# A change to a kernel

A Trainium2 kernel in raw Bass. Each change is traced through the code before it is run; then its result is given, and at the end why.

## The kernel

This version passes the check below. Parts that the changes do not touch are left out, as marked.

~~~python
from contextlib import ExitStack
import numpy as np
import concourse.bass as bass
from concourse import mybir
F32 = mybir.dt.float32
F32R = mybir.dt.float32r
BF16 = mybir.dt.bfloat16
U8 = mybir.dt.uint8
U32 = mybir.dt.uint32
I32 = mybir.dt.int32
ALU = mybir.AluOpType
ACT = mybir.ActivationFunctionType
AXX = mybir.AxisListType.X
P = 128
BATCH, T, D, H, HID, CTX = 2, 1024, 256, 16, 1024, 77
# ... lines 16 to 19 left out
NP = H // 2
NG = H // 4
SLOT = 64
# ... lines 23 to 26 left out
CHUNK = 512
NC = T // CHUNK
SCALE = DH ** -0.5
EPS = 1e-5
NEG = -3.0e38
# ... lines 32 to 37 left out
UNITS = [(hh, qt, half) for qt in range(NT) for half in range(1 + qt // 4) for hh in (1, 0)]
NU = len(UNITS)
STEPS = [(g, c, kb) for g in range(NG) for c in range(NC) for kb in range(4 * c + 4)]
LAST = len(STEPS)
# ... lines 42 to 73 left out
ROUND_AT = {r: n for n, r in enumerate(ROUNDS)}
# ... lines 75 to 83 left out
XROUND_AT = {r: n for n, r in enumerate(XROUNDS)}
# ... lines 85 to 89 left out
PER = dict(
    x_t_in=16, ctx_in=80, x_in=16, rows_in0=64 * NG, rows_in1=64 * NG, xrows_in0=64 * NG, xrows_in1=64 * NG,
    filled=3, qk_mm=NT, v_mm=NT, rope_mul=3 * NT, rope_add=NT, v_evac=NT,
    ctx_mm=2, ctx_add=2, ctx_stage=3, ctx_turn=2, ctx_evac=4,
    stage_hi=2 * NP, stage_lo=2 * NP, round_mm=len(ROUNDS), turn_evac=4 * NP, rows_evac=NP, y_norm=4 * NG,
    max_mm=NU * NP, max_red=NU * NP, max_op=3 * NP, score_mm=4 * LAST, exp_done=4 * LAST,
# ... lines 96 to 128 left out
SLOT_AT = {slot: n for n, slot in enumerate(SLOTS)}
# ... lines 130 to 149 left out
for _c, _layers, _a, _b, _burst, _split in PLAN:
    _a, _b = SLOT_AT[_a], SLOT_AT[_b]
    _work = [(n, i) for n, (c, layer, m) in enumerate(GROUPS) if c == _c and layer in _layers
             for i in range(16 if layer in ("h1", "h2", "w3") else 4)]
    for _j, (n, i) in enumerate(_work):
# ... lines 155 to 161 left out
        for _m in range(KH):
            F_SPLIT[SLOT_AT[_split] + _m // 2].append((_c, _layers[0], _m))
for _n, (_c, _layer, _m) in enumerate(GROUPS):
    if _layer == "w2":
        F_SPLIT[F_DONE[_n] + 1].append((_c, "gate", _m))
F_AFTER = [[n for n in range(len(GROUPS)) if F_DONE[n] == k - 1] for k in range(END_SLOT)]
F_FINISH = [[n for n in range(len(GROUPS)) if F_DONE[n] == k - 2 and GROUPS[n][1] == "w3"] for k in range(END_SLOT)]
LAYER_NUMBER = {"gate": 0, "w1": 0, "h1": 1, "h2": 2}
RING = 6
def ring_uses(n):
    c, layer, m = GROUPS[n]
    pieces = {"w1": [m // 2], "w2": [m // 2], "h1": [PIECE_H[0] + m], "h2": [PIECE_H[1] + m],
              "w3": [PIECE_W3, PIECE_W3 + 1]}[layer]
    return [PIECES * c + i for i in pieces]
RING_LAST = [max(n for n in range(len(GROUPS)) if r in ring_uses(n)) for r in range(NC * PIECES)]
RING_FILL = [[r for r in range(RING, NC * PIECES) if F_DONE[RING_LAST[r - RING]] + 1 == k] for k in range(END_SLOT)]
def decoder_layer(nc, a):
    with ExitStack() as ctx:
        def sb(name, shape, dt):
            return ctx.enter_context(nc.sbuf_tensor(name, shape, dt))
        w_proj = sb("w_proj", [P, KD, D], F32)
        w_q = sb("w_q", [P, KD, D], F32)
        w_o = sb("w_o", [P, KD, D], F32)
        bias_q = sb("bias_q", [P, D], F32)
        bias_o = sb("bias_o", [P, D], F32)
        scale_w3 = sb("scale_w3", [P, D], F32)
        scales = sb("scales", [P, 4, KH], F32)
        half_scale = sb("half_scale", [P, 2, KH], F32)
# ... lines 190 to 195 stand in the diff
        xmask_t = sb("xmask_t", [P, T], BF16)
        kx_t = sb("kx_t", [P, NP, 2 * CP], F32R)
        vx = sb("vx", [P, VROW], F32)
        low_max = sb("low_max", [P, 1], F32)
        low_any = sb("low_any", [1, 1], I32)
        max_raw = sb("max_raw", [P, 2, 2, 2, NT], F32)
        max_split = sb("max_split", [P, 2, 2, 2, NT], F32R)
        max_rows = sb("max_rows", [32, 2, P], F32R)
        recip = sb("recip", [P, 16], F32)
        stats = [sb(n, [P, 2, 6], F32) for n in ("ln_stats", "o_stats")]
        mean_var = [sb(n, [P, 2, 2], F32) for n in ("ln_mean", "o_mean")]
        var_eps = [sb(n, [P, 2, 1], F32) for n in ("ln_var", "o_var")]
        rstd = [sb(n, [P, 2, 1], F32) for n in ("ln_rstd", "o_rstd")]
        tok0 = sb("tok0", [P, NT, D], F32)
        late = (nc.sbuf_base + 31) // 32 * 32
        tok = [tok0, nc.alloc_sbuf_tensor_at("tok1", [P, NT, D], F32, offset=late)]
        w_qkv = nc.alloc_sbuf_tensor_at("w_qkv", [P, KD, 3 * D], F32, offset=late)
        cos_t = nc.alloc_sbuf_tensor_at("cos_t", [P, NT, DH], F32, offset=late + 6144)
        sin_t = nc.alloc_sbuf_tensor_at("sin_t", [P, NT, DH], F32, offset=late + 6656)
        ARENA = 93184
        arena = [late + 8192, late + 8192 + ARENA]
        def at(q, name, shape, dt, offset):
            return nc.alloc_sbuf_tensor_at(f"{name}_s{q}", shape, dt, offset=arena[q] + offset)
        def both(name, shape, dt, offset):
            return [at(q, name, shape, dt, offset) for q in range(BATCH)]
        O_V, O_QK, O_STAGE, O_T = 0, 9216, 25600, 33792
        O_P = O_T + QKBUF * 8192
        O_Y = O_P + 16384
# ... lines 224 to 226 left out
        stage = [[at(q, f"stage_{n}", [P, NT * 2, 4, DH], F32R, O_STAGE + 4096 * i) for i, n in enumerate("qk")] for q in range(BATCH)]
        turned = [[[at(q, f"{n}_t{b}", [P, T], F32R, O_T + 8192 * b + 4096 * i) for i, n in enumerate("qk")]
                   for b in range(QKBUF)] for q in range(BATCH)]
        x_t = both("x_t", [P, KD, T], F32, O_T + 8192 * (QKBUF - 1))
        prob = [[at(q, f"prob{i}", [P, CHUNK], F32, O_P + 2048 * i) for i in range(8)] for q in range(BATCH)]
        y_sb = both("y_sb", [P, CHUNK], F32, O_Y)
        rope_a = [[at(q, f"rope_a{i}", [P, CHUNK], F32, O_P + 2048 * i) for i in range(2)] for q in range(BATCH)]
        rope_b = [[at(q, f"rope_b{i}", [P, CHUNK], F32, O_P + 4096 + 2048 * i) for i in range(2)] for q in range(BATCH)]
# ... lines 235 to 237 left out
        bias_kv = both("bias_kv", [P, 2, D], F32, O_P + 14336)
# ... lines 239 to 243 left out
        x_hl = [[at(q, f"x_{n}", [P, KD, T], F32R, 8192 * i) for i, n in enumerate(("hi", "lo"))] for q in range(BATCH)]
        resid_f = [[at(q, f"resid_f{i}", [P, D], F32, O_Y + 1024 * i) for i in range(2)] for q in range(BATCH)]
        xmask_u8 = at(0, "xmask_u8", [P, NT, CTX], U8, O_T)
        xmask_t_u8 = at(0, "xmask_t_u8", [CTX, T], U8, O_T + 4096)
        checked = at(1, "checked", [P, PIECES - 1, PW], F32, 0)
        low_bits = at(1, "low_bits", [P, PW], U32, ARENA - 4096)
        raw = [at(0, f"raw{m}", [P, CHUNK], F32, 16384 + 2048 * m) for m in range(KH)]
        hid_f = [at(0, f"hid_f_{n}", [P, KH, CHUNK], F32R, O_T + 16384 * i) for i, n in enumerate(("hi", "lo"))]
        ring_at = [O_P + 4096 * i for i in range(4)] + [O_T + 4 * 8192, O_T + 4 * 8192 + 4096]
        ring = [at(0, f"ring{i}", [P, PW], F32, ring_at[i]) for i in range(RING)]
        home_at = [4096 * i for i in range(4)] + [ring_at[i] for i in (2, 3, 4, 5)] + [16384 + 4096 * i for i in range(4)] + \
                  [O_T + 4096 * i for i in range(8)] + [ring_at[i] for i in (0, 1)]
        home = [at(0, f"home{i}", [P, PW], F32, home_at[i]) for i in range(PIECES)]
        hid = [[at(1, f"hid{b}_{n}", [P, KH, CHUNK], F32R, 25600 + 32768 * b + 16384 * i)
                for i, n in enumerate(("hi", "lo"))] for b in range(2)]
        act_raw = [at(1, f"act_raw{i}", [P, CHUNK], F32, 16384 + 2048 * i) for i in range(3)]
        silu_sb = at(1, "silu_sb", [P, CHUNK], F32, 22528)
        bank = [ctx.enter_context(nc.psum_tensor(f"bank{i}", [P, CHUNK], F32)) for i in range(8)]
        def sem(name):
            return ctx.enter_context(nc.semaphore(name))
        w_in, mask_in, scratch_in = sem("w_in"), sem("mask_in"), sem("scratch_in")
        w_qkv_in, rope_in, check_in, check_last_in = sem("w_qkv_in"), sem("rope_in"), sem("check_in"), sem("check_last_in")
        ring_in = [sem(f"ring_in{i}") for i in range(RING)]
        home_in = [sem(f"home_in{i}") for i in range(4)]
        set_pool, set_dve = sem("set_pool"), sem("set_dve")
        out_done = sem("out_done")
        S = {n: sem(n) for n in PER}
        for n in """check_op flag_mm flag_set f_mm f_evac f_gelu f_gate1 f_gate2 f_hi f_lo
# ... lines 272 to 278 stand in the diff
            minus_half=minus_half, ones=ones, out_done=out_done, prob=prob, qk_tok=qk_tok, qx_t=qx_t, raw=raw, recip=recip,
            resid=resid, resid_f=resid_f, ring=ring, ring_in=ring_in, rope_a=rope_a, rope_b=rope_b, rope_in=rope_in, rstd=rstd,
            scale_w3=scale_w3, scales=scales, scratch_in=scratch_in, set_dve=set_dve, set_pool=set_pool, silu_sb=silu_sb,
            sin_t=sin_t, stage=stage, stats=stats, tok=tok, turned=turned, v_sb=v_sb, var_eps=var_eps, vx=vx, w_in=w_in,
            w_kv=w_kv, w_o=w_o, w_proj=w_proj, w_q=w_q, w_qkv=w_qkv, w_qkv_in=w_qkv_in, x1_t=x1_t, x_hl=x_hl, x_t=x_t,
            x_tok=x_tok, xmask_bias=xmask_bias, xmask_t=xmask_t, xmask_t_u8=xmask_t_u8, xmask_u8=xmask_u8, y_sb=y_sb, y_t=y_t)
        with nc.Block() as block:
            build_layer(block, L, S)
def build_layer(block, L, S):
    a = L["a"]
    bank, ident, tok, turned, stage, prob = (L[k] for k in ("bank", "ident", "tok", "turned", "stage", "prob"))
    x_t, qk_tok, x_tok, v_sb, y_sb, kx_t, vx = (L[k] for k in ("x_t", "qk_tok", "x_tok", "v_sb", "y_sb", "kx_t", "vx"))
    w_kv, ctx_t, kx_tok = L["w_kv"], L["ctx_t"], L["kx_tok"]
    max_raw, max_split, max_rows, recip = L["max_raw"], L["max_split"], L["max_rows"], L["recip"]
    y_t, x1_t, resid, resid_f, qx_t = L["y_t"], L["x1_t"], L["resid"], L["resid_f"], L["qx_t"]
    x_hl, hid, act_raw, silu_sb, scales, half_scale = (L[k] for k in ("x_hl", "hid", "act_raw", "silu_sb", "scales", "half_scale"))
    raw, hid_f, ring, home, ring_in, home_in = (L[k] for k in ("raw", "hid_f", "ring", "home", "ring_in", "home_in"))
    stats, mean_var, var_eps, rstd = L["stats"], L["mean_var"], L["var_eps"], L["rstd"]
    low_bits, low_max, low_any, checked = L["low_bits"], L["low_max"], L["low_any"], L["checked"]
    w_in, out_done, set_pool, set_dve = L["w_in"], L["out_done"], L["set_pool"], L["set_dve"]
    A_BANK, Y, R = [bank[i] for i in A_BANKS], bank[Y_BANK], bank[R_BANK]
    S_BANK = [[bank[i] for i in banks] for banks in S_BANKS]
    def wait(eng, q, name, n):
        eng.wait_ge(S[name], PER[name] * q + n)
    def first_sequence_done(eng):
        wait(eng, 0, "x_lo", NT)
    def round_bank(n, early):
        return Y if n < early and n % 2 else R
    def qkt(q, p, which):
        return turned[q][p % QKBUF][which]
    def unit_bank(q, n):
        return bank[n % SHARED[q]] if n < 2 * NU else A_BANK[n % 2]
    def x_unit_bank(q, n):
        return bank[n % SHARED[q]] if n < XSHARED else A_BANK[n % 2]
# ... lines 313 to 326 left out
    def _(sp):
        def load_tokens(q):
            sp.dma_start(x_t[q][:], a["x_t"][q].rearrange("(k p) t -> p k t", p=P)).then_inc(S["x_t_in"], 16)
        def load_context(q):
            sp.dma_start(ctx_t[q][:], a["ctx_t"][q].rearrange("(k p) t -> p k t", p=P)).then_inc(S["ctx_in"], 16)
            for i, n in enumerate(("w_k", "w_v")):
                sp.dma_start(w_kv[q][:, i], a[n].rearrange("(k p) n -> p k n", p=P)).then_inc(S["ctx_in"], 16)
            for i, n in enumerate(("bk", "bv")):
                sp.dma_start(L["bias_kv"][q][:, i], a[n].rearrange("(o n) -> o n", o=1).to_broadcast([P, D])).then_inc(S["ctx_in"], 16)
        def move_rows(q, p):
            wait(sp, q, "rows_evac", p + 1)
            wait(sp, q, "turn_evac", 4 * p + 4)
            wait(sp, q, "max_mm", NU * (p + 1))
            for hh in range(2):
                for r in range(2):
                    q0 = 16 * hh + 8 * r
                    row = SLOT * hh + MROW + r
                    sp.dma_start(qkt(q, p, 0)[row:row + 1, :].bitcast(F32), max_rows[q0:q0 + 8, p % 2, :].bitcast(F32)).then_inc(S[f"rows_in{p % 2}"], 16)
# ... lines 345 to 352 left out
        def cross_attention(q, s):
# ... lines 354 to 359 left out
            for hh in range(2):
                for r in range(2):
                    q0 = 16 * hh + 8 * r
                    row = SLOT * hh + MROW + r
# ... lines 364 to 381 left out
        for dst, name in ((L["bias_q"], "bq"), (L["bias_o"], "bo"), (L["scale_w3"], "s3")):
            sp.dma_start(dst[:], a[name].rearrange("(o n) -> o n", o=1).to_broadcast([P, D])).then_inc(w_in, 16)
# ... lines 384 to 433 left out
    def _(pe):
        mm = pe.matmul
        def project_qk(q, t):
            if t >= 2:
                wait(pe, q, "rope_mul", 3 * (t - 1))
            for k in range(KD):
                i = mm(bank[QK_BANKS[t % 2]][:], x_t[q][:, k, P * t:P * (t + 1)], L["w_qkv"][:, k, 0:2 * D], start=k == 0, stop=k == KD - 1)
            i.then_inc(S["qk_mm"], 1)
        def project_v(q, t):
            if t >= 2:
                wait(pe, q, "v_evac", t - 1)
            for k in range(KD):
                i = mm(bank[V_BANKS[q][t % 2]][:, 0:D], x_t[q][:, k, P * t:P * (t + 1)], L["w_qkv"][:, k, 2 * D:3 * D], start=k == 0, stop=k == KD - 1)
            i.then_inc(S["v_mm"], 1)
        def project_ctx(q):
            wait(pe, q, "ctx_in", 80)
            for i in range(2):
                for k in range(KD):
                    m = mm(bank[i][0:CTX, 0:D], ctx_t[q][:, k], w_kv[q][:, i, k], start=k == 0, stop=k == KD - 1)
                m.then_inc(S["ctx_mm"], 1)
        def turn_ctx(q, j):
            if j == 0:
                wait(pe, q, "ctx_stage", 3)
            for i in range(4):
                p = 4 * j + i
                pair = stage[q][1][0:CTX, 2 * p:2 * p + 2].rearrange("p h a e -> p (h a e)").bitcast(F32)
                m = pe.transpose(bank[j][:, P * i:P * i + CTX], pair, ident[0:CTX, 0:CTX])
            m.then_inc(S["ctx_turn"], 1)
        def use_round(q, rounds, at, key, prefix):
            n, early = at[key], XEARLY if prefix else EARLY
            if n >= 1 and n >= early:
                pe.wait_ge(*consumer(q, rounds, n - 1, prefix))
            if 2 <= n <= early:
                pe.wait_ge(*consumer(q, rounds, n - 2, prefix))
            return round_bank(n, early)
        def values_bank_free(q, rounds, early, prefix):
            pe.wait_ge(*consumer(q, rounds, early - 1, prefix))
            pe.wait_ge(*consumer(q, rounds, early - 2, prefix))
        def turn(q, p, i):
            if i == 0:
                wait(pe, q, "stage_hi", 2 * (p + 1))
                wait(pe, q, "stage_lo", 2 * (p + 1))
            out = use_round(q, ROUNDS, ROUND_AT, ("turn", p, i), "")
            st = stage[q][i // 2][:].bitcast(F32)
            for j in range(4):
                t = 4 * (i % 2) + j
                m = pe.transpose(out[:, P * j:P * (j + 1)], st[:, 2 * t:2 * t + 2].rearrange("p h a e -> p (h a e)"), ident[:])
            m.then_inc(S["round_mm"], 1)
        def max_unit(q, p, u):
            n = NU * p + u
            if u == 0:
                wait(pe, q, "turn_evac", 4 * (p + 1))
            ahead = SHARED[q] if p < 2 else 2
            if n >= ahead:
                wait(pe, q, "max_red", n - ahead + 1)
# ... lines 489 to 495 stand in the diff
            src = max_split[:, p % 2].rearrange("p h r t -> p (h r t)").bitcast(F32)
            pe.transpose(out[0:32, 0:P], src, ident[:]).then_inc(S["round_mm"], 1)
        def y_turn(q, n):
            wait(pe, q, "y_evac", n + 1)
            use_round(q, ROUNDS, ROUND_AT, ("y", n, 0), "")
            for i in range(4):
                m = pe.transpose(R[:, P * i:P * (i + 1)], y_sb[q][:, P * i:P * (i + 1)], ident[:])
            m.then_inc(S["round_mm"], 1)
        def score_bank_free(q, name, s, j):
            if S_BANKS[q][j] in S_BANKS[q][:j]:
                wait(pe, q, name, 4 * s + j - 1)
            elif s:
                wait(pe, q, name, 4 * (s - 1) + max(i for i in range(4) if S_BANKS[q][i] == S_BANKS[q][j]) + 1)
        def score(q, s, j):
            g, c, kb = STEPS[s]
            if s % NS == 0 and j == 0:
                wait(pe, q, "rows_in0", 64 * (g + 1))
                wait(pe, q, "rows_in1", 64 * (g + 1))
            q0 = max(0, kb - 4 * c) * P
            score_bank_free(q, "exp_done", s, j)
            if s == 0 and j == 0:
                wait(pe, q, "max_red", 2 * NU)
            p, r = 2 * g + j // 2, slice(SLOT * (j % 2), SLOT * (j % 2 + 1))
            mm(S_BANK[q][j][:, 0:CHUNK - q0], qkt(q, p, 1)[r, P * kb:P * (kb + 1)],
               qkt(q, p, 0)[r, CHUNK * c + q0:CHUNK * (c + 1)], start=True, stop=True).then_inc(S["score_mm"], 1)
        def values(q, s):
            g, c, kb = STEPS[s]
            wait(pe, q, "exp_done", 4 * s + 4)
# ... lines 524 to 532 left out
            for j in range(4):
                m = mm(Y[32 * j:32 * (j + 1), q0:CHUNK], v_window(v_sb[q][:, kb], 4 * g + j),
                       prob[q][4 * (s % 2) + j][:, 0:CHUNK - q0], start=kb == 0, stop=kb == 4 * c + 3)
            m.then_inc(S["av_done"], 1)
        def norm_out(q, k, what, t):
# ... lines 538 to 545 left out
            return bank[norm_bank(q, k, what, t)]
        def y_to_features(q, k, t):
            if t == 0:
                wait(pe, q, "xy_norm" if k else "y_norm", 8 if k else 14)
                wait(pe, q, "xmax_red" if k else "max_red", (3 if k else NU) * NP)
# ... lines 551 to 557 left out
        def project_out(q, k, t):
            wait(pe, q, "yt_evac", NT * k + t + 1)
            out = norm_out(q, k, "proj", t)
            for i in range(KD):
                m = mm(out[:, 0:D], y_t[q][t % 2][:, i], L["w_o" if k else "w_proj"][:, i], start=i == 0, stop=i == KD - 1)
# ... lines 563 to 569 left out
        def project_q(q, t):
# ... lines 571 to 574 left out
            for i in range(KD):
                m = mm(out[:, 0:D], x1_t[q][t % 2][:, i], L["w_q"][:, i], start=i == 0, stop=i == KD - 1)
# ... lines 577 to 597 left out
        def x_max(q, p, u):
# ... lines 599 to 607 left out
            mm(out.rearrange("p (t h k) -> p t h k", h=2, k=CP), L["ident_bf"][:], mask, start=True, stop=False)
            for i in range(nt):
                t = t0 + i
                m = mm(out[:, 2 * CP * i:2 * CP * (i + 1)], qx_t[q][p][:, P * t:P * (t + 1)], kx_t[:, p], start=False, stop=i == nt - 1)
# ... lines 612 to 617 left out
        def x_scores(q, s):
# ... lines 619 to 624 left out
            for j in range(4):
                score_bank_free(q, "xexp_done", s, j)
                p, hh = 2 * g + j // 2, j % 2
                r = slice(SLOT * hh, SLOT * (hh + 1))
                mm(S_BANK[q][j][0:CTX, :], kx_t[r, p, CP * hh:CP * hh + CTX],
                   qx_t[q][p][r, CHUNK * c:CHUNK * (c + 1)], start=True, stop=True).then_inc(S["xscore_mm"], 1)
        def x_values(q, s):
# ... lines 632 to 638 left out
            for j in range(4):
                m = mm(Y[32 * j:32 * (j + 1), :], v_window(vx[0:CTX], 4 * g + j),
# ... lines 641 to 660 left out
        def f_product(n, i, exact):
            c, layer, m = GROUPS[n]
            out, last = bank[F_BANKS[n % 2]], 3 if layer in ("w1", "w2") else 15
# ... lines 664 to 673 left out
            if layer in ("w1", "w2"):
                tile = ring[ring_uses(n)[0] % RING]
                o = mm(out[:], view(tile_w12(tile[:], m, int(layer == "w2"), k), True),
                       view(x_hl[0][part][:, k, CHUNK * c:CHUNK * (c + 1)]), start=i == 0, stop=i == last)
            else:
# ... lines 679 to 682 left out
                if layer == "w3":
                    tile = ring[ring_uses(n)[k // 4] % RING]
                    o = mm(out[:, 0:D], view(hid_f[part][:, k, P * m:P * (m + 1)]), view(tile_w3(tile[:], k), True),
                           start=i == 0, stop=i == last)
                else:
                    tile = ring[ring_uses(n)[0] % RING]
                    o = mm(out[:], view(tile_h(tile[:], k), True), view(hid_f[part][:, k]), start=i == 0, stop=i == last)
# ... lines 690 to 711 left out
        def ffn(exact):
# ... lines 713 to 716 left out
            for c in range(NC):
                tokens = slice(CHUNK * c, CHUNK * (c + 1))
                wait(pe, 1, "xt_evac", NT + 4 * (c + 1))
                wait(pe, 1, "x_lo", 4 * (c + 1))
                for m in range(KH):
                    for i in range(2):
# ... lines 723 to 726 left out
                        out = bank[(36 * c + n) % FFN_BANKS]
                        for k in range(KD):
                            for part in range(2):
                                o = mm(out[:], weight(tile_w12(home[m // 2][:], m, i, k)), view(x_hl[1][part][:, k, tokens]),
# ... lines 731 to 734 left out
                for layer in range(2):
                    src = hid[layer]
                    for m in range(KH):
# ... lines 738 to 741 left out
                        out = bank[(36 * c + n) % FFN_BANKS]
                        for k in range(KH):
# ... lines 744 to 746 left out
                            for part in range(2):
                                o = mm(out[:], weight(tile_h(home[PIECE_H[layer] + m][:], k)), view(src[part][:, k]),
                                       start=k + part == 0, stop=(k, part) == (KH - 1, 1))
                        o.then_inc(S["ffn_mm"], 1)
                for i in range(4):
                    n = 32 + i
                    group_free(c, n)
                    out = bank[(36 * c + n) % FFN_BANKS]
                    for k in range(KH):
# ... lines 756 to 758 left out
                        for part in range(2):
                            o = mm(out[:, 0:D], view(hid[0][part][:, k, P * i:P * (i + 1)]), weight(tile_w3(home[PIECE_W3 + k // 4][:], k)),
# ... lines 761 to 797 left out
        def cross_attention(q, s, slot=None, exact=True):
            if s == -XSTAGE:
                wait(pe, q, "q_add", NT)
            if 0 <= s + XTURN < NP:
                x_turn(q, s + XTURN, 0)
            if 0 <= s < XLAST:
                x_scores(q, s)
            if 0 <= s + XTURN < NP:
                x_turn(q, s + XTURN, 1)
            if 0 <= s + XMAX < NP:
                for u in range(3):
                    x_max(q, s + XMAX, u)
            if 0 <= s + XROWS < NP:
                x_rows(q, s + XROWS)
            f_products(slot, exact)
            if 0 <= s - 1 < XLAST:
                x_values(q, s - 1)
            if 0 <= s - 2 < XLAST:
                x_y_turn(q, s - 2)
            norm_products(q, 1, s, ("yt", "proj", "xt"))
        def second_sequence(exact):
            for k, (stage_name, s) in enumerate(SLOTS):
                if stage_name == "Q":
                    projections(1, s, k, exact)
                if stage_name == "S":
                    attention(1, s, k, exact)
                if stage_name == "X":
                    cross_attention(1, s, k, exact)
# ... lines 826 to 832 stand in the diff
        for t in range(NT + V_LAG):
            projections(0, t)
        pe.wait_ge(w_in, 16 * 7)
        for s in range(FIRST_STEP, S_END):
            attention(0, s)
        pe.wait_ge(S["check_op"], PIECES + 3)
        wait(pe, 0, "q_add", NT)
        mm(S_BANK[0][3][0:1, 0:1], low_max[:], L["ones"][:], start=True, stop=True).then_inc(S["flag_mm"], 1)
        for s in range(-XSTAGE, XNORM + NT + 4):
            if s == -XMAX:
                pe.wait_ge(S["flag_set"], 1)
            cross_attention(0, s)
        first_sequence_done(pe)
        wait(pe, 1, "x_t_in", 16)
        with pe.register("low_bits_any") as found:
            pe.reg_load(found, low_any[0:1, 0:1])
            with pe.If_eq(found, 0):
                second_sequence(exact=True)
            with pe.If_ne(found, 0):
                second_sequence(exact=False)
    @block.scalar
    def _(act):
        def evac_round(q, rounds, at, key, prefix, out, name, rows=P, columns=CHUNK):
            wait(act, q, prefix + "round_mm", at[key] + 1)
            src = round_bank(at[key], XEARLY if prefix else EARLY)[0:rows, 0:columns]
            act.activation(out, src, ACT.Copy).then_inc(S[prefix + name], 1)
        def v_evac(q, t):
            wait(act, q, "v_mm", t + 1)
            if t == 0:
                wait(act, q, "filled", 3)
            act.activation(v_sb[q][:, t, 0:H * VW].rearrange("p (h w) -> p h w", w=VW)[:, :, 0:DH],
                           bank[V_BANKS[q][t % 2]][:, 0:D].rearrange("p (h e) -> p h e", e=DH), ACT.Copy).then_inc(S["v_evac"], 1)
        def ctx_evac(q, j):
            wait(act, q, "ctx_turn", j + 1)
            for hh in range(2):
                r = slice(SLOT * hh, SLOT * (hh + 1))
                act.activation(kx_t[r, 4 * j:4 * j + 4, CP * hh:CP * hh + CTX],
                               bank[j][r].rearrange("p (q k) -> p q k", k=P)[:, :, 0:CTX], ACT.Copy).then_inc(S["ctx_evac"], 1)
        def turn_evac(q, p, i):
            if p >= QKBUF:
                wait(act, q, "score_mm", 4 * NS * ((p - QKBUF) // 2 + 1))
            c = CHUNK * (i % 2)
            evac_round(q, ROUNDS, ROUND_AT, ("turn", p, i), "", qkt(q, p, i // 2)[:, c:c + CHUNK], "turn_evac")
# ... lines 876 to 879 left out
        def exps(q, s, heads):
            g, c, kb = STEPS[s]
            n = CHUNK - max(0, kb - 4 * c) * P
# ... lines 883 to 887 left out
        def yt_evac(q, k, t):
# ... lines 889 to 894 left out
            act.activation(y_t[q][t % 2][:], bank[norm_bank(q, k, "yt", t)][:, 0:D].rearrange("p (k n) -> p k n", k=KD), ACT.Copy).then_inc(S["yt_evac"], 1)
        def xt_evac(q, k, t):
# ... lines 897 to 900 left out
            act.activation(out, bank[norm_bank(q, k, "xt", t)][:, 0:D].rearrange("p (k n) -> p k n", k=KD), ACT.Copy).then_inc(S["xt_evac"], 1)
# ... lines 902 to 913 left out
        def f_work(slot):
            for n in F_AFTER[slot]:
# ... lines 916 to 919 left out
                out = bank[F_BANKS[n % 2]]
# ... lines 921 to 940 left out
            if 0 <= s < LAST:
                exps(q, s, (0, 1))
            for kind, i, j in ROUNDS:
                if kind == "turn" and turn_step(i, j) == s:
                    turn_evac(q, i, j)
                if kind == "rows" and rows_step(i) == s:
                    rows_evac(q, i)
            if 0 <= s < LAST:
                exps(q, s, (2, 3))
            norm_evacs(q, 0, s)
        def cross_attention(q, s):
            if s == -XSTAGE:
                wait(act, q, "q_mm", NT)
                wait(act, q, "ln_done", NT)
            if 0 <= s + XTURN < NP:
                evac_round(q, XROUNDS, XROUND_AT, ("turn", s + XTURN, 0), "x", qx_t[q][s + XTURN][:, 0:CHUNK], "turn_evac")
            if 0 <= s < XLAST:
                x_exps(q, s)
            if 0 <= s + XTURN < NP:
                evac_round(q, XROUNDS, XROUND_AT, ("turn", s + XTURN, 1), "x", qx_t[q][s + XTURN][:, CHUNK:T], "turn_evac")
            if 0 <= s + XROWS < NP:
                p = s + XROWS
                if p >= 2:
                    wait(act, q, f"xrows_in{p % 2}", 64 * (p // 2))
                else:
                    wait(act, q, f"rows_in{p % 2}", 64 * NG)
                evac_round(q, XROUNDS, XROUND_AT, ("rows", p, 0), "x", max_rows[:, p % 2], "rows_evac", 32, P)
            if s == XNORM:
# ... lines 969 to 975 stand in the diff
            attention(0, s)
        act.wait_ge(S["check_op"], PIECES + 3)
        for s in range(-XSTAGE, XNORM + NT + 4):
            cross_attention(0, s)
        first_sequence_done(act)
        act.wait_ge(set_dve, 5)
        for k in range(END_SLOT):
            f_work(k)
            stage_name, s = SLOTS[k] if k < len(SLOTS) else ("E", 0)
            if stage_name == "Q":
                projections(1, s)
            if stage_name == "S":
                attention(1, s)
            if stage_name == "X":
                cross_attention(1, s)
        for c in range(NC):
            for m in range(KH):
                act.wait_ge(S["ffn_mm"], 36 * c + 2 * m + 1)
                if c or m:
                    act.wait_ge(S["ffn_gate"], 8 * c + m)
                act.activation(silu_sb[:], bank[(36 * c + 2 * m) % FFN_BANKS][:], ACT.Silu, scale=scales[:, 0, m:m + 1]).then_inc(S["ffn_act"], 1)
                if c == 0:
                    norm_evacs(1, 1, FFN_STEP + m)
            for layer in range(2):
                for m in range(KH):
                    r = 24 * c + 8 + 8 * layer + m
                    n = 36 * c + 16 + 8 * layer + m
                    act.wait_ge(S["ffn_mm"], n + 1)
                    act.wait_ge(S["act_hi"], r - 2)
                    act.wait_ge(S["act_lo"], r - 2)
                    act.activation(act_raw[r % 3][:], bank[n % FFN_BANKS][:], ACT.Gelu, scale=scales[:, 2 + layer, m:m + 1]).then_inc(S["ffn_act"], 1)
    @block.vector
    def _(dve):
        tt = dve.tensor_tensor
        def rope(q, t):
# ... lines 1011 to 1013 left out
            x = bank[QK_BANKS[t % 2]][:].rearrange("p (h e) -> p h e", e=DH)
# ... lines 1015 to 1020 left out
        def ctx_add(q):
            wait(dve, q, "ctx_in", 80)
            wait(dve, q, "ctx_mm", 1)
            tt(kx_tok[q][0:CTX].rearrange("p a h e -> p (a h e)"), bank[0][0:CTX, 0:D], L["bias_kv"][q][0:CTX, 0], ALU.add).then_inc(S["ctx_add"], 1)
            wait(dve, q, "ctx_mm", 2)
            tt(vx[0:CTX, 0:H * VW].rearrange("p (h w) -> p h w", w=VW)[:, :, 0:DH],
               bank[1][0:CTX, 0:D].rearrange("p (h e) -> p h e", e=DH),
               L["bias_kv"][q][0:CTX, 1].rearrange("p (h e) -> p h e", e=DH), ALU.add).then_inc(S["ctx_add"], 1)
            wait(dve, q, "ctx_add", 1)
            wait(dve, q, "filled", 3)
            k = kx_tok[q][0:CTX].rearrange("p a h e -> p (a h) e")
            st = stage[q][1][0:CTX]
            for i, part in enumerate((0, 2)):
                dve.tensor_copy(st[:, :, part], k).then_inc(S["ctx_stage"], 1)
            wait(dve, q, "ctx_stage", 2)
            tt(st[:, :, 1], k, st[:, :, 0].bitcast(F32), ALU.subtract).then_inc(S["ctx_stage"], 1)
        def stage_hi(q, p):
            if p == 0:
                wait(dve, q, "rope_add", NT)
                wait(dve, q, "ctx_turn", 2)
                wait(dve, q, "filled", 3)
            else:
                wait(dve, q, "round_mm", ROUND_AT[("turn", p - 1, 3)] + 1)
            for i in range(2):
                src = qk_tok[q][:, i, p].rearrange("p t (h e) -> p (t h) e", h=2).unsqueeze(2).to_broadcast([P, 2 * NT, 2, DH])
                dst = stage[q][i][:, :, 0:3 if i else 2:2 if i else 1]
                dve.tensor_copy(dst, src).then_inc(S["stage_hi"], 1)
            for i in range(2) if p == 0 else ():
                wait(dve, q, "stage_hi", i + 1)
                src = qk_tok[q][:, i, p].rearrange("p t (h e) -> p (t h) e", h=2)
                tt(stage[q][i][:, :, 1 if i else 2], src, stage[q][i][:, :, 0].bitcast(F32), ALU.subtract).then_inc(S["stage_lo"], 1)
        def reduce_unit(q, p, u):
            n = NU * p + u
            hh, qt, half = UNITS[u]
            if u == 0 and p >= 2:
                wait(dve, q, "max_op", 3 * (p - 1))
            wait(dve, q, "max_mm", n + 1)
# ... lines 1058 to 1065 stand in the diff
        def split_max(q, p):
            raw_max, sp = max_raw[:, p % 2], max_split[:, p % 2]
            wait(dve, q, "max_red", NU * (p + 1))
            tt(raw_max[:, :, 0, 4:NT], raw_max[:, :, 0, 4:NT], raw_max[:, :, 1, 4:NT], ALU.max).then_inc(S["max_op"], 1)
            wait(dve, q, "max_op", 3 * p + 1)
            if p >= 2:
                wait(dve, q, "round_mm", ROUND_AT[("rows", p - 2, 0)] + 1)
            dve.tensor_scalar(sp[:, :, 0], raw_max[:, :, 0], -1.0, None, ALU.mult).then_inc(S["max_op"], 1)
            wait(dve, q, "max_op", 3 * p + 2)
            dve.scalar_tensor_tensor(out=sp[:, :, 1], in0=raw_max[:, :, 0], scalar=-1.0, in1=sp[:, :, 0].bitcast(F32),
                                     op0=ALU.mult, op1=ALU.subtract).then_inc(S["max_op"], 1)
        def y_evac(q, n, x=""):
            if n:
                at, rounds = (XROUND_AT, "xround_mm") if x else (ROUND_AT, "round_mm")
                wait(dve, q, rounds, at[("y", n - 1, 0)] + 1)
            wait(dve, q, x + "av_done", n + 1 if x else CHUNK_END[n])
            dve.tensor_copy(y_sb[q][:], Y[:]).then_inc(S[x + "y_evac"], 1)
        def y_norm(q, n, x=""):
            at = XROUND_AT if x else ROUND_AT
            wait(dve, q, x + "round_mm", at[("y", n, 0)] + 1)
            g, c = (n % NG, n // NG) if x else CHUNKS[n]
            y = R[:].rearrange("p (i j e) -> p i j e", i=4, j=4)
            rc = recip[:].rearrange("p (i j o) -> p i j o", i=4, j=4)
            if n:
                wait(dve, q, x + "y_norm", 2 * n)
            dve.reciprocal(rc, y[:, :, :, DH:DH + 1]).then_inc(S[x + "y_norm"], 1)
            wait(dve, q, x + "y_norm", 2 * n + 1)
            out = tok[q][:, 4 * c:4 * c + 4, 4 * DH * g:4 * DH * (g + 1)].rearrange("p i (j e) -> p i j e", e=DH)
# ... lines 1094 to 1110 left out
        def residual(q, k, t):
# ... lines 1112 to 1119 left out
            tt(resid[q][t % 2][:], bank[norm_bank(q, k, "proj", t)][:, 0:D], x_tok[q][:, t], ALU.add).then_inc(S["ln_add"], 1)
            ln_stats(n, resid[q][t % 2][:])
        def q_add(q, t):
            wait(dve, q, "q_mm", t + 1)
            tt(qk_tok[q][:, 0, :, t], bank[norm_bank(q, 0, "q", t)][:, 0:D].rearrange("p (a e) -> p a e", a=NP),
               L["bias_q"][:].rearrange("p (a e) -> p a e", a=NP), ALU.add).then_inc(S["q_add"], 1)
# ... lines 1126 to 1136 left out
        def x_reduce(q, p, u):
# ... lines 1138 to 1144 left out
            dst = max_raw[:, p % 2, :, 0, t0:t0 + nt].rearrange("p h t -> p t h")
            dve.tensor_reduce(dst, src, AXX, ALU.max).then_inc(S["xmax_red"], 1)
# ... lines 1147 to 1155 left out
        def x_mask(q, s):
            for j in range(2):
                wait(dve, q, "xexp_done", 4 * s + j + 1)
                pr = prob[q][4 * (s % 2) + j][0:CTX]
                tt(pr, pr, L["xmask_t"][0:CTX, CHUNK * (s // NG):CHUNK * (s // NG + 1)], ALU.mult).then_inc(S["xmask_dve"], 1)
        def input_lo(q, t):
            wait(dve, q, "xt_evac", NT + t + 1)
            sl = slice(P * t, P * (t + 1))
            tt(x_hl[q][1][:, :, sl], bank[norm_bank(q, 1, "xt", t)][:, 0:D].rearrange("p (k n) -> p k n", k=KD),
# ... lines 1165 to 1208 left out
        def f_work(slot):
            for n in F_AFTER[slot]:
                c, layer, m = GROUPS[n]
                out = bank[F_BANKS[n % 2]]
# ... lines 1213 to 1229 left out
        def hi_part(r, dst):
            dve.tensor_copy(dst, act_raw[r % 3][:]).then_inc(S["act_hi"], 1)
# ... lines 1232 to 1236 left out
        def attention(q, s):
# ... lines 1238 to 1249 left out
            for n in range(2 * NG):
                if y_step(n) == s:
                    y_norm(q, n)
                if CHUNK_END[n] == s:
                    y_evac(q, n)
            if q == 0 and s == LAST:
                dve.wait_ge(S["check_op"], PIECES + 1)
                dve.tensor_scalar(low_bits[:], low_bits[:], LOWBITS, None, ALU.bitwise_and).then_inc(S["check_op"], 1)
                dve.wait_ge(S["check_op"], PIECES + 2)
                dve.tensor_reduce(low_max[:], low_bits[:], AXX, ALU.max).then_inc(S["check_op"], 1)
            norm_work(q, 0, s)
        def cross_attention(q, s):
            if 0 <= s + XSTAGE < NP:
                x_stage_hi(q, s + XSTAGE)
            if 0 <= s + XMAX < NP:
                for u in range(3):
                    x_reduce(q, s + XMAX, u)
                x_split_max(q, s + XMAX)
            if 0 <= s < XLAST:
                x_mask(q, s)
            if 0 <= s - 1 < XLAST:
                y_evac(q, s - 1, "x")
            if 0 <= s - 2 < XLAST:
                y_norm(q, s - 2, "x")
            norm_work(q, 1, s)
        dve.memset(L["xmask_bias"][:], 0.0).then_inc(set_dve, 1)
        dve.wait_ge(L["mask_in"], 32)
        dve.wait_ge(set_dve, 1)
# ... lines 1278 to 1284 stand in the diff
        dve.tensor_scalar(half_scale[:, 0], scales[:, 0], 0.5, None, ALU.mult).then_inc(set_dve, 1)
        dve.wait_ge(set_dve, 4)
        tt(half_scale[:, 1], half_scale[:, 0], scales[:, 1], ALU.mult).then_inc(set_dve, 1)
        for s in range(FIRST_STEP, S_END):
            attention(0, s)
        dve.wait_ge(S["flag_mm"], 1)
        dve.tensor_copy(low_any[:], S_BANK[0][3][0:1, 0:1]).then_inc(S["flag_set"], 1)
        for s in range(-XSTAGE, XNORM + NT + 4):
            cross_attention(0, s)
        first_sequence_done(dve)
        for k in range(END_SLOT):
            f_work(k)
            stage_name, s = SLOTS[k] if k < len(SLOTS) else ("E", 0)
            if stage_name == "Q":
                projections(1, s)
            if stage_name == "S":
                attention(1, s)
            if stage_name == "X":
                cross_attention(1, s)
        for c in range(NC):
            for m in range(KH):
                r, n = 24 * c + m, 36 * c + 2 * m + 1
                dve.wait_ge(S["ffn_mm"], n + 1)
                dve.wait_ge(S["ffn_act"], 24 * c + m + 1)
                if r >= 3:
                    dve.wait_ge(S["act_hi"], r - 2)
                    dve.wait_ge(S["act_lo"], r - 2)
                dve.scalar_tensor_tensor(out=act_raw[r % 3][:], in0=bank[n % FFN_BANKS][:], scalar=scales[:, 1, m:m + 1],
                                         in1=silu_sb[:], op0=ALU.mult, op1=ALU.mult).then_inc(S["ffn_gate"], 1)
# ... lines 1314 to 1322 left out
            for i in range(5):
                if i < 4:
                    n = 36 * c + 32 + i
                    dve.wait_ge(S["ffn_mm"], n + 1)
                    out_stats(1, 4 * c + i, bank[n % FFN_BANKS][:, 0:D])
# ... lines 1328 to 1330 left out
    def _(pool):
        pt = pool.tensor_tensor
        def fill(q):
# ... lines 1334 to 1346 left out
        def select(q, s):
            if not on_diagonal(s):
                return
            for j in range(4):
                wait(pool, q, "exp_done", 4 * s + j + 1)
                pr = prob[q][4 * (s % 2) + j][:, 0:P]
                pool.affine_select(out=pr, in_=pr, compare_op=ALU.is_ge, fill=0.0, base=0,
                                   pattern=[[1, P]], channel_multiplier=-1).then_inc(S["select_done"], 1)
# ... lines 1355 to 1379 left out
        def attention(q, s):
            for p in range(1, NP):
                if stage_step(p) == s:
                    stage_lo(q, p)
            if 0 <= s < LAST:
                select(q, s)
            for t in range(NT):
                if norm_step(t) + 1 == s:
                    ln_rstd(2 * NT * q + t)
            for t in range(NT):
                if norm_step(t) + 2 == s:
                    wait(pool, q, "ln_done", t + 1)
                    pt(x_tok[q][:, t], tok[q][:, t], L["bias_o"][:], ALU.add).then_inc(S["bo_add"], 1)
        def cross_attention(q, s):
            if 1 <= s + XSTAGE < NP:
                p = s + XSTAGE
                wait(pool, q, "xstage_hi", p + 1)
                src = qk_tok[q][:, 0, p].rearrange("p t (h e) -> p (t h) e", h=2)
                pt(stage[q][0][:, :, 2], src, stage[q][0][:, :, 0].bitcast(F32), ALU.subtract).then_inc(S["xstage_lo"], 1)
            if 0 <= s < XLAST:
                for j in range(2, 4):
                    wait(pool, q, "xexp_done", 4 * s + j + 1)
                    pr = prob[q][4 * (s % 2) + j][0:CTX]
                    pt(pr, pr, L["xmask_t"][0:CTX, CHUNK * (s // NG):CHUNK * (s // NG + 1)], ALU.mult).then_inc(S["xmask_pool"], 1)
            if 0 <= s - XNORM - 1 < NT:
                ln_rstd(2 * NT * q + NT + s - XNORM - 1)
        pool.memset(ident[:], 0.0).then_inc(set_pool, 1)
        pool.memset(L["ident_bf"][:], 0.0).then_inc(set_pool, 1)
        pool.memset(L["causal_bf"][:], 0.0).then_inc(set_pool, 1)
        pool.memset(L["ones"][:], 1.0).then_inc(set_pool, 1)
# ... lines 1410 to 1422 stand in the diff
            projections(0, t)
        pool.wait_ge(w_in, 16 * 7)
        for s in range(FIRST_STEP, S_END):
            attention(0, s)
        pool.wait_ge(S["check_op"], PIECES + 3)
        fill(1)
        for s in range(-XSTAGE, XNORM + NT + 4):
            cross_attention(0, s)
        first_sequence_done(pool)
        for k in range(END_SLOT):
            f_work(k)
            stage_name, s = SLOTS[k] if k < len(SLOTS) else ("E", 0)
            if stage_name == "Q":
                projections(1, s)
            if stage_name == "S":
                attention(1, s)
            if stage_name == "X":
                cross_attention(1, s)
        for c in range(NC):
            for r in range(24):
                n = 24 * c + r
                dst = hid[0 if r < 8 or r >= 16 else 1]
                pool.wait_ge(S["act_hi"], n + 1)
                pt(dst[1][:, r % 8], act_raw[n % 3][:], dst[0][:, r % 8].bitcast(F32), ALU.subtract).then_inc(S["act_lo"], 1)
                if c == 0 and FFN_STEP + r - XNORM - 1 < NT:
                    ln_rstd(3 * NT + FFN_STEP + r - XNORM - 1)
            for i in range(4):
                out_rstd(NT + 4 * c + i)
# ... lines 1451 to 1490 left out
~~~

## The check

Each version is built for the chip and then run in the instruction-level simulator with its race detector on. The run must end, and the outputs must be finite and agree with the reference within bounds. A version can fail by a data race, a semaphore race, a deadlock, NaN or inf, wrong values, a read of memory that it has not written, or a refusal by the build. The simulator fills memory that was never written with NaN and refuses most reads of bytes that still belong to an earlier tile.

## Change 1, to the kernel above

~~~diff
--- before.py
+++ after.py
@@ -190,6 +190,8 @@
         ident = sb("ident", [P, P], F32)
         ident_bf = sb("ident_bf", [P, P], BF16)
         causal_bf = sb("causal_bf", [P, CHUNK], BF16)
+        ident_half = sb("ident_half", [P, 2, P], BF16)
+        causal_half = sb("causal_half", [P, 2, P], BF16)
         ones = sb("ones", [P, 1], F32)
         minus_half = sb("minus_half", [P, 1], F32)
         xmask_bias = sb("xmask_bias", [P, NT, CP], BF16)
@@ -272,7 +274,7 @@
                  ffn_mm ffn_act ffn_gate act_hi act_lo""".split():
             S[n] = sem(n)
         L = dict(
-            a=a, act_raw=act_raw, bank=bank, bias_kv=bias_kv, bias_o=bias_o, bias_q=bias_q, causal_bf=causal_bf,
+            a=a, act_raw=act_raw, bank=bank, bias_kv=bias_kv, bias_o=bias_o, bias_q=bias_q, causal_bf=causal_bf, ident_half=ident_half, causal_half=causal_half,
             check_in=check_in, check_last_in=check_last_in, checked=checked, cos_t=cos_t, ctx_t=ctx_t, half_scale=half_scale, hid=hid, hid_f=hid_f, home=home,
             home_in=home_in, ident=ident, ident_bf=ident_bf, kx_t=kx_t, kx_tok=kx_tok, low_any=low_any, low_bits=low_bits,
             low_max=low_max, mask_in=mask_in, max_raw=max_raw, max_rows=max_rows, max_split=max_split, mean_var=mean_var,
@@ -489,7 +491,12 @@
             hh, qt, half = UNITS[u]
             k0, k1 = CHUNK * half, min(CHUNK * (half + 1), P * (qt + 1))
             out, r = unit_bank(q, n), slice(SLOT * hh, SLOT * (hh + 1))
-            mm(out[:, 0:k1 - k0], qkt(q, p, 0)[r, P * qt:P * (qt + 1)], qkt(q, p, 1)[r, k0:k1], start=True, stop=True).then_inc(S["max_mm"], 1)
+            diagonal = q == 0 and k1 == P * (qt + 1)
+            m = mm(out[:, 0:k1 - k0], qkt(q, p, 0)[r, P * qt:P * (qt + 1)], qkt(q, p, 1)[r, k0:k1], start=True, stop=not diagonal)
+            if diagonal:
+                for i in range(2):
+                    m = mm(out[:, k1 - k0 - P:k1 - k0], L["ident_half"][r, i], L["causal_half"][r, i], start=False, stop=i == 1)
+            m.then_inc(S["max_mm"], 1)
         def rows(q, p):
             wait(pe, q, "max_op", 3 * (p + 1))
             out = use_round(q, ROUNDS, ROUND_AT, ("rows", p, 0), "")
@@ -826,7 +833,7 @@
                 if stage_name == "E":
                     f_products(k, exact)
             ffn(exact)
-        pe.wait_ge(set_pool, 10)
+        pe.wait_ge(set_pool, 16)
         pe.wait_ge(set_dve, 3)
         wait(pe, 0, "x_t_in", 16)
         pe.wait_ge(L["w_qkv_in"], 16)
@@ -969,7 +976,7 @@
                 wait(act, q, "xstage_lo", NP)
                 wait(act, q, "xstage_hi", NP)
             norm_evacs(q, 1, s)
-        act.wait_ge(set_pool, 10)
+        act.wait_ge(set_pool, 16)
         for t in range(NT + V_LAG):
             projections(0, t)
         for s in range(FIRST_STEP, S_END):
@@ -1058,8 +1065,8 @@
             left = P * (qt + 1) - CHUNK * half
             out = unit_bank(q, n)
             dst = max_raw[:, p % 2, hh, half, qt:qt + 1]
-            if left > CHUNK:
-                dve.tensor_reduce(dst, out[:], AXX, ALU.max).then_inc(S["max_red"], 1)
+            if left > CHUNK or q == 0:
+                dve.tensor_reduce(dst, out[:, 0:min(left, CHUNK)], AXX, ALU.max).then_inc(S["max_red"], 1)
             else:
                 dve.tensor_tensor_reduce(out=out[:, 0:left], in0=out[:, 0:left], in1=L["causal_bf"][:, CHUNK - left:CHUNK],
                                          scale=1.0, scalar=NEG, op0=ALU.add, op1=ALU.max, accum_out=dst).then_inc(S["max_red"], 1)
@@ -1278,7 +1285,7 @@
         dve.tensor_scalar(L["xmask_bias"][:, :, 0:CTX], L["xmask_u8"][:], 1.0, -NEG, ALU.subtract, ALU.mult).then_inc(set_dve, 1)
         dve.tensor_copy(L["xmask_t"][0:CTX], L["xmask_t_u8"][:]).then_inc(set_dve, 1)
         dve.wait_ge(L["rope_in"], 16 * 2)
-        dve.wait_ge(set_pool, 10)
+        dve.wait_ge(set_pool, 16)
         for t in range(NT):
             projections(0, t)
         dve.wait_ge(w_in, 16 * 7)
@@ -1410,13 +1417,22 @@
         pool.memset(L["minus_half"][:], -0.5).then_inc(set_pool, 1)
         pool.memset(kx_t[:].bitcast(F32), 0.0).then_inc(set_pool, 1)
         pool.memset(vx[:], 1.0).then_inc(set_pool, 1)
-        pool.wait_ge(set_pool, 7)
+        pool.memset(L["ident_half"][:], 0.0).then_inc(set_pool, 1)
+        pool.memset(L["causal_half"][:], 0.0).then_inc(set_pool, 1)
+        pool.wait_ge(set_pool, 9)
         for m in (ident, L["ident_bf"]):
             pool.affine_select(out=m[:], in_=m[:], compare_op=ALU.not_equal, fill=1.0, base=0,
                                pattern=[[-1, P]], channel_multiplier=1).then_inc(set_pool, 1)
         last = L["causal_bf"][:, CHUNK - P:CHUNK]
         pool.affine_select(out=last, in_=last, compare_op=ALU.is_ge, fill=NEG, base=0,
                            pattern=[[-1, P]], channel_multiplier=1).then_inc(set_pool, 1)
+        for i, r in enumerate((slice(0, SLOT), slice(SLOT, P))):
+            pool.wait_ge(set_pool, 12 + 2 * i)
+            pool.affine_select(out=L["ident_half"][r], in_=L["ident_half"][r], compare_op=ALU.not_equal, fill=1.0, base=0,
+                               pattern=[[SLOT, 2], [-1, P]], channel_multiplier=1).then_inc(set_pool, 1)
+            pool.affine_select(out=L["causal_half"][r], in_=L["causal_half"][r], compare_op=ALU.is_ge, fill=NEG, base=0,
+                               pattern=[[SLOT, 2], [-1, P]], channel_multiplier=1).then_inc(set_pool, 1)
+        pool.wait_ge(set_pool, 16)
         fill(0)
         pool.memset(low_bits[:], 0).then_inc(S["check_op"], 1)
         for t in range(NT):
~~~

### Trace

1. Hunks in order.
 - Two new SBUF tensors, `ident_half` and `causal_half`, each [128, 2, 128] BF16.
 - Both names are added to `L`.
 - `max_unit`: for q == 0 diagonal units, two BF16 matmuls accumulate after the QK product, and `max_mm` moves to the last one.
 - The PE, ACT and DVE waits on `set_pool` go from 10 to 16.
 - `reduce_unit`: for q == 0, a plain `tensor_reduce` over `out[:, 0:min(left, CHUNK)]` always.
 - Pool: two more memsets, the wait goes 7 to 9, four `affine_select` with waits 12 and 14, then a wait for 16.

2. Space. Each tensor takes 2*128*2 = 512 bytes, so `late` grows by 1024.
 - Weights 3*2048 = 6144, three [P, D] tensors 3072, scales 128 + 64, `ident` 512, `ident_bf` 256, `causal_bf` 1024, `ones` and `minus_half` 64 padded: 11264.
 - With CP about 80: `xmask_bias` 1280, `xmask_t` 2048, `kx_t` 5120. `vx` is about 1152, since `v_sb` has 9216 bytes for eight rows if laid out alike. Running total 20864.
 - `low_*` 64, `max_raw` and `max_split` 512, `max_rows` 1024, `recip` 64, the stats family about 320, `tok0` 8192: `late` is about 31040 above the start of the first named tensor.
 - The arenas end at late + 8192 + 2*93184 = late + 194560, about 225600 before and 226624 after, counted from the start of the first named tensor.
 - The Trainium skill gives 224 KiB active, 229376 bytes, so about 2750 bytes remain, less whatever lies below the first named tensor. The skill's figure of about 208 KiB after the DMA scratch cannot be the limit applied here, since the version before already sits above it. CP is left out; `x_max` puts 2*CP*3 columns in a 512-column bank, so CP is at most 85, which adds at most 400 bytes. The sum fits the physical size. The exact limit of the builder is unseen.
 - The shift is a multiple of 32 and every arena offset is relative, so overlays keep their relations.

3. Setup counts. The memsets are `ident`, `ident_bf`, `causal_bf`, `ones`, `minus_half`, `kx_t`, `vx`: 7, and two more make 9. `pool.wait_ge(set_pool, 9)` therefore means that all memsets completed, whichever order they finish in. Two identity selects and the causal one give 12. Loop i=0 waits 12 and adds 2 = 14; i=1 waits 14 and adds 2 = 16. The last wait is 16. Each threshold equals everything issued so far, so no wait can be met by a different subset. Are PE, ACT and DVE still covered for `causal_bf` and `ident`? Those arrive by 12, and the waits ask for 16. A hidden lower wait on `set_pool` is not visible.

4. Could the extra Pool wait make a cycle? The four selects wait only for Pool's own earlier increments, so 16 is reached without any other engine. `fill(0)` comes afterwards; its first consumers wait on `filled`. No cycle appears.

5. Contents of the halves. For a row k in a 64-row slice, plane i and column c, the select value is k + 64i - c.
 - `ident_half`: `not_equal` keeps 0 and fills 1 at c = 64i + k. Plane 0, k=0 gives column 0; plane 0, k=63 column 63; plane 1, k=0 column 64; plane 1, k=63 column 127.
 - `causal_half`: 0 where c <= 64i + k, NEG elsewhere.
 - The product of plane i sums over k of ident[k, m]*causal[k, c], which for m = 64i + k is the causal row m. Rows of the other plane get 0 * NEG, a finite zero. Over both planes all 128 rows receive their mask once.

6. Question: in the slice 64..127, is the channel number counted from the slice or from partition 0? Both loop passes use `base=0`, so the code assumes the slice. The Trainium skill does not say. Under the other reading, for head half 1, plane 0 would have its ones at columns 64+k with matching causal rows 64+k, and plane 1 none. Rows 0..63 of hh=1 would then stay unmasked, and their maximum would include later keys. The maximum only shifts the exponent; a finite, somewhat larger shift cancels when y is divided by its sum. So even that reading would change little unless scores were extreme. The masking of probabilities is done by `select` and is not changed.

7. Matmul operands. Stationary `ident_half[r, i]` is [64, 128] and moving `causal_half[r, i]` is [64, 128], both BF16 in SBUF on the same partitions; output is [128, 128] fp32 in PSUM. Shapes agree. Mixed dtypes within a group: each instruction reads its own pair, and `x_max` already groups an `ident_bf` product with F32R `qx_t`/`kx_t` products. NEG = -3.0e38 lies inside the bf16 range, and score + NEG does not overflow for ordinary scores.

8. Accumulation. The first product has `start=True` over columns 0:k1-k0, clearing the bank's bits and setting those columns. The mask products write `k1 - k0 - P : k1 - k0` with `start=False`. By the Trainium skill's PSUM page they add where bits are set, and all those columns were just set on all four quadrants.
 - qt=0: k1=128, columns 0:128.
 - qt=3: k1=512, diagonal, 384:512.
 - qt=4, half 0: k1=512 against 640, not diagonal, `stop=True`.
 - qt=4, half 1: k0=512, k1=640, 0:128. qt=7, half 1: 384:512.

9. Row tiles. The PSUM page warns that writes from different row tiles must not meet in one bank. All three matmuls use the same `r`: hh=1 is partitions 64..127 throughout, hh=0 is 0..63. The next unit uses another bank through `unit_bank`, and reuse waits for `max_red` at n - ahead + 1.

10. Hand-off. `m.then_inc(S["max_mm"], 1)` sits on the last matmul in both branches, so one increment per unit remains and `wait(dve, q, "max_mm", n + 1)` covers the mask adds, since matmuls complete in program order. `move_rows` waits of NU*(p+1) are unaffected.

11. Reduction for q == 0. qt=0: left=128, reads 0:128. qt=3 reads 0:512. qt=4 half 0: left=640, min gives 512, unmasked and correct. qt=7 half 1: left=512. All read columns are written. One PSUM input and an SBUF [128, 1] destination are used, as in the old `left > CHUNK` branch. The old in-place PSUM write disappears, with no reader. `max_raw` gets the same values as before.

12. For q == 1, `diagonal` is False and `left > CHUNK or q == 0` falls back to the old branch, consistent on both engines, with `causal_bf` untouched.

13. Weighing. No fault was found. The residual risks are the space limit (less than 2.7 KiB left) and the channel numbering of step 6, which is mild in effect. The riskiest new access is the PE read of `ident_half` and `causal_half`, closed by `pe.wait_ge(set_pool, 16)` against exactly 16 increments. The forecast is a pass.

Verdict before the run: it passes the check (chance of passing: 88 in 100).

### Result

The version passed the check. It also gave the right result on a Trainium2 chip.

## Why change 1 passed

A near version failed with a data race:

~~~text
RaceCondition: Serialization hazard (Pool instruction with Q7 core 0 writing SBUF partitions 64-79 then Pool instruction with Q7 core 4 writing SBUF partitions 64-79): the earlier instruction is Pool instruction #21 and engine Pool is only synchronized with Pool instructions through #19 when the current instruction issues; two Q7 cores both reading, or both writing, the same 16 SBUF partitions at the same time can corrupt data and hang the Pool engine (seen on trn2 hardware). Make the Pool engine wait for the earlier instruction's completion before it issues the current one.
Earlier instruction:
[cut]
~~~

From that version to this one:

~~~diff
--- before.py
+++ after.py
@@ -1433,4 +1433,5 @@
             pool.affine_select(out=L["causal_half"][r], in_=L["causal_half"][r], compare_op=ALU.is_ge, fill=NEG, base=0,
                                pattern=[[SLOT, 2], [-1, P]], channel_multiplier=1).then_inc(set_pool, 1)
+        pool.wait_ge(set_pool, 16)
         fill(0)
         pool.memset(low_bits[:], 0).then_inc(S["check_op"], 1)
~~~

The change is most easily broken on the Pool queue. The `affine_select` calls with `r = slice(SLOT, P)` start at partition 64. Cores are counted from the operand's start, so core 0 writes partitions 64-79 there. In an instruction starting at partition 0, those partitions belong to core 4. The GPSIMD page says that consecutive Pool instructions are no barrier between cores; the message adds that two cores writing the same 16 partitions can corrupt data and hang the engine.

Inside the loop, `pool.wait_ge(set_pool, 12 + 2 * i)` guards the change of map: at i=1 it waits for 14, which covers every earlier memset and select. The two i=1 selects share one map. After them the map changes back, and `pool.wait_ge(set_pool, 16)` closes that edge, since 9 + 3 + 4 = 16 increments.

The near version lacks only that line. Its message names instruction #21, core 0 writing 64-79, then core 4 writing 64-79, with Pool synchronized only through #19. The pair is likely an i=1 select and the first full-height write of `fill(0)`, whose body is left out.

The mask sum holds too: `start=True` sets all columns that the two `start=False` products add to, and one `max_mm` increment follows the last of them.

The trace in hindsight. Steps 3 and 8 carry the forecast: the `set_pool` counts of 9, 12, 14 and 16, and the PSUM group. Recounted, they hold.

The trace is incomplete, though. Step 3 treats the waits as counts and step 4 looks only for a cycle, so neither asks why Pool itself waits for 16 before `fill(0)`. Step 13 names the PE read as the riskiest access; the near run shows the Pool core handover needed its own line.

The pass settles that the build accepts the space. Step 6's channel numbering stays open, because the trace itself shows either reading could pass. Step 2 estimated left-out sizes, and step 4 spoke of `filled` consumers without the printed body of `fill`.

To carry over. When a change adds Pool compute instructions whose operands start at a partition other than 0, check that Pool waits for completion both before them and before the next instruction whose start gives the same partitions to other cores.
